# A change to a kernel

A Trainium2 kernel in raw Bass. Each change is traced through the code before it is run; then its result is given, and at the end why.

## The inputs

From the reference program:

~~~python
kernel_name = 'mk_metaformer_d2_conv_nhwc384_r4_b9c3c1'
~~~

The reference program's inputs, by name, type and shape:

~~~text
x: float32 [16, 32, 32, 96]
L0_conv_Wc: float32 [96, 96]
L0_conv_bc: float32 [96]
L0_conv_Wo: float32 [96, 96]
L0_conv_bo: float32 [96]
L0_conv_W1h: float32 [2, 96]
L0_conv_b1h: float32 [2]
L0_conv_W2h: float32 [1024, 8]
L0_conv_b2h: float32 [1024]
L0_conv_W1w: float32 [2, 96]
L0_conv_b1w: float32 [2]
L0_conv_W2w: float32 [1024, 8]
L0_conv_b2w: float32 [1024]
L0_ffn_gate_w: float32 [96, 4]
L0_ffn_gate_b: float32 [4]
L0_ffn_w1: float32 [4, 96, 384]
L0_ffn_b1: float32 [4, 384]
L0_ffn_w2: float32 [4, 384, 96]
L0_ffn_b2: float32 [4, 96]
L1_conv_W_in: float32 [96, 428]
L1_conv_W_conv: float32 [3, 3, 1, 224]
L1_conv_b_conv: float32 [224]
L1_conv_dt_bias: float32 [12]
L1_conv_A_log: float32 [12]
L1_conv_D_param: float32 [12]
L1_conv_gamma: float32 [192]
L1_conv_beta: float32 [192]
L1_conv_W_out: float32 [192, 96]
L1_ffn_gate_w: float32 [96, 4]
L1_ffn_gate_b: float32 [4]
L1_ffn_w1: float32 [4, 96, 384]
L1_ffn_b1: float32 [4, 384]
L1_ffn_w2: float32 [4, 384, 96]
L1_ffn_b2: float32 [4, 96]
~~~

## The kernel

This version passes the check below. Parts that the changes do not touch are left out, as marked.

~~~python
from contextlib import ExitStack
import concourse.bass as bass
from concourse import mybir
ALU = mybir.AluOpType
ACT = mybir.ActivationFunctionType
AX = mybir.AxisListType
F32 = mybir.dt.float32
F32R = mybir.dt.float32r
P = 128
IMG, SIDE, D = 16, 32, 96
PACK = P // SIDE
G = IMG // PACK
Q = 4
NQ = SIDE // Q
NT = G * NQ
BANK = 512
E0 = 2
SEG = 8
NV = 2 * D + 2 * E0
NEXP, HID = 4, 384
NC = NEXP * HID // P
CPE = HID // P
INNER, NH, HD, NS = 192, 12, 16, 16
CONV = INNER + 2 * NS
XB = CONV + NS
TAPS = 9
CENTRE = TAPS // 2
CONSTS = 4 * P + SIDE + 16
ARENA = 20000
RING = 6
LAG = RING - 1
SPLITS = [0, NC * P, NC * P + NC * D, NC * P + NC * D + 2 * BANK, NC * P + NC * D + (2 + RING) * BANK]
SPLITS.append(SPLITS[-1] + NEXP)
SLOTS = 2
CONVD = CONV + NH
PARTS = [0, 2 * SLOTS * Q * P, 3 * SLOTS * Q * P]
# ... lines 37 to 39 left out
SPLIT = max(SPLITS[-1], PARTS[-1])
POOL_CHUNKS = [1, 3, 5, 7, 9, 11]
HEAD, TAIL = 2 * Q, SIDE // 2
MIXC, FFNC, SSMC = 52, 26, 416
def need(eng, sem, count):
    if not isinstance(count, int) or count > 0:
        eng.wait_ge(sem, count)
def tiles(eng, tile):
    tile(0)
    tile(1)
    with eng.Fori(1, NT // 2 - 1) as pair:
        tile(pair * 2, 0)
        tile(pair * 2 + 1, 1)
    tile(NT - 2)
    tile(NT - 1)
class Chain:
    def __init__(self, eng, sem):
        self.eng, self.sem, self.base, self.n = eng, sem, 0, 0
    def done(self, ins):
        ins.then_inc(self.sem, 1)
        self.n += 1
    def wait(self):
        self.eng.wait_ge(self.sem, self.base + self.n)
    def link(self, ins):
        self.done(ins)
        self.wait()
    def enter(self, i, per):
        self.start = self.base + self.n
        self.base, self.n = i * per + self.start, 0
    def leave(self, rounds, per):
        assert self.n == per, (self.n, per)
        self.base, self.n = self.start + rounds * per, 0
def metaformer(nc, inp, out, stop=9):
    with ExitStack() as ctx:
        def sb(name, shape, dt=F32):
            return ctx.enter_context(nc.sbuf_tensor(name, shape, dt))
        def sem(name):
            return ctx.enter_context(nc.semaphore(name))
        ps = ctx.enter_context(nc.psum_tensor("ps", [P, 8, BANK], F32))
# ... lines 79 to 92 left out
        w1 = sb("w1", [D + 1, NC * P])
        w2 = sb("w2", [P, NC, D])
        b2 = sb("b2", [D, NEXP])
        gw = sb("gw", [D + 1, NEXP])
        xn = sb("xn", [P, SIDE, D])
        rounded = sb("rounded", [P, 2, SPLIT], F32R)
        w1r, w2r, xtr, hidr, gwr = (rounded[:, :, a:b] for a, b in zip(SPLITS[:-1], SPLITS[1:]))
        w2r = w2r.rearrange("p s (c d) -> p s c d", d=D)
        hidr = hidr.rearrange("p s (r n) -> p s r n", r=RING)
        xtr = xtr.rearrange("p s (t n) -> p s t n", t=2)
# ... lines 103 to 111 left out
        def part(*shape):
            n = 1
            for s in shape:
                n *= s
            ap = arena[:, top[0]:top[0] + n]
            top[0] += n
            assert top[0] <= ARENA, top[0]
            names = "abcd"[:len(shape)]
            if len(shape) == 1:
                return ap
            return ap.rearrange(f"p ({' '.join(names)}) -> p {' '.join(names)}", **dict(zip(names[1:], shape[1:])))
# ... lines 123 to 139 left out
        at = part(2, SIDE, SIDE)
# ... lines 141 to 189 left out
        b_apart = part(2, Q, P)
        ct = part(2, Q, SIDE)
        xdt = part(2, Q, NH, HD)
        xw = part(2, Q, NH, HD)
        xd = part(2, Q, NH, HD)
        g4 = part(2, BANK)
        rr = part(Q, NH, SIDE)
        spare = xn[:, 2 * Q:, :].rearrange("p a b -> p (a b)")
        b_rows, c_apart = (spare[:, n * 2 * Q * P:(n + 1) * 2 * Q * P].rearrange("p (k q t) -> p k q t", k=2, q=Q) for n in range(2))
        const_in, mix_in, ffn_in, x_in = sem("const_in"), sem("mix_in"), sem("ffn_in"), sem("x_in")
        ssm_in, x_out = sem("ssm_in"), sem("x_out")
        dve_chain, pool_chain, act_chain = sem("dve_chain"), sem("pool_chain"), sem("act_chain")
        ones_set, prep_pe, prep_done = sem("ones_set"), sem("prep_pe"), sem("prep_done")
        stage_end, waited = sem("stage_end"), sem("waited")
        var_ready, rstd_ready = sem("var_ready"), sem("rstd_ready")
        m_ln, m_b01_pe, m_b01_ev = sem("m_ln"), sem("m_b01_pe"), sem("m_b01_ev")
        m_v_pe, m_v_ev, m_yb, m_yt_pe, m_yt_ev = (sem(n) for n in ("m_v_pe", "m_v_ev", "m_yb", "m_yt_pe", "m_yt_ev"))
        m_z_pe, m_sub, m_exp, m_at, m_w_pe, m_w_add = (sem(n) for n in ("m_z_pe", "m_sub", "m_exp", "m_at", "m_w_pe", "m_w_add"))
        ffn_sems = []
        for l in range(2):
            ffn_sems.append({n: sem(f"f{l}_{n}") for n in (
                "ln", "xt_pe", "xt", "gate_pe", "gate_d", "tanh", "up", "gelu", "low", "low_pool", "down", "y_ev", "yt_pe", "comb")})
        s = {n: sem("s_" + n) for n in (
            "ln", "b0_pe", "b0_ev", "hi", "x3", "cv", "cv_th", "cv_ev", "z_pe", "z_th", "z_ev", "raw", "exp_dt", "a", "cs", "ex",
            "w", "folded", "bt", "apart", "r", "xdt", "xw", "xd", "d_pe", "l", "m", "y_pe", "y", "ds_pe", "s1", "state", "u", "gate", "o_pe", "o_add", "var_y", "rstd_y")}
        block = ctx.enter_context(nc.Block())
        def bank(b, n=1):
            return ps[:, b:b + n, :].rearrange("p a b -> p (a b)")
        def experts_due(t, c, lag):
            first, last = (isinstance(t, int) and t == n for n in (0, NT - 1))
            for before in (0, 1):
                e, n = divmod(c - lag + NC * before, CPE)
                if n == CPE - 1 and 0 <= e < NEXP and not (before and (first or c >= NC)):
                    yield before, e
        def layer_norm(dve, ch, src, dst, n, width, which_eps, count, ready, part=None, own=None):
            if part != 1:
                row_stats(dve, ch, src, n, width, which_eps, own or token_norm)
            if part == 0:
                return
            _, mom, _, has_rstd = own or token_norm
            dve.wait_ge(has_rstd, count)
            mo = mom[:, :, 0:n]
            for r in range(n):
                i = dve.tensor_scalar(dst(r), src(r), mo[:, 0, r:r + 1], mo[:, 5, r:r + 1], ALU.subtract, ALU.mult)
                if ready is not None and (r + 1) % Q == 0:
                    i.then_inc(ready, 1)
        token_norm = (stats, moments, var_ready, rstd_ready)
        y_norm = (stats_y, moments_y, s["var_y"], s["rstd_y"])
        def row_stats(dve, ch, src, n, width, which_eps, own):
            sums, mom, has_var, _ = own
            for r in range(n):
                i = dve.bn_stats(sums[:, r, :], src(r))
                ch.done(i)
            ch.wait()
            sv = sums[:, 0:n, :]
            mo = mom[:, :, 0:n]
            ch.done(dve.tensor_tensor(mo[:, 0, :], sv[:, :, 1], sv[:, :, 4], ALU.add))
            ch.done(dve.tensor_tensor(mo[:, 1, :], sv[:, :, 1], sv[:, :, 4], ALU.subtract))
            ch.link(dve.tensor_tensor(mo[:, 2, :], sv[:, :, 2], sv[:, :, 5], ALU.add))
            ch.done(dve.tensor_scalar(mo[:, 0, :], mo[:, 0, :], 0.5, None, ALU.mult))
# ... lines 250 to 252 left out
        def rstd(pool, n, count, own=None):
            _, mom, has_var, has_rstd = own or token_norm
            pool.wait_ge(has_var, count)
            pool.tensor_tensor(mom[:, 5, 0:n], mom[:, 4, 0:n], half_neg[:, 0:n], ALU.pow).then_inc(has_rstd, 1)
        LN_FFN0 = G
        LN_MIX1 = LN_FFN0 + NT
        LN_FFN1 = LN_MIX1 + NT
        def steps_of_rows(eng, step, enter=None, leave=None, weights=None):
            for r in range(-HEAD, TAIL):
                if r == 0 and weights:
                    weights()
                step(0, r)
            with eng.Fori(0, G - 1) as g:
                if enter:
                    enter(g)
                for r in range(TAIL, TAIL + SIDE):
                    step(g, r)
                if leave:
                    leave()
            for r in range(TAIL + SIDE * (G - 1), SIDE * G + TAIL):
                step(0, r)
        def row(g, r, lag):
            i = r - lag
            return i if not isinstance(g, int) or 0 <= i < G * SIDE else None
        def quad(g, r, lag):
            i = row(g, r, lag)
            return None if i is None or i % Q else i // Q
        T_AHEAD, U_LAG = 3, 11
        BETWEEN = (T_AHEAD + U_LAG) // Q + 1
        def before_t(g, k):
            return g * (3 * NQ) + (k + 2 * (max(0, k - (BETWEEN - 1)) if isinstance(g, int) else k - (BETWEEN - 1)))
        def before_u(g, c):
            return g * (3 * NQ) + (2 * c + (min(c + BETWEEN, NT) if isinstance(g, int) else c + BETWEEN))
        @block.sync
        def _(sp_):
            sp_.dma_start(consts[:, :], inp["consts"]).then_inc(const_in, 16)
            for g in range(G):
                if g:
                    sp_.wait_ge(x_in, 64 * g)
                for b in range(PACK):
                    sp_.dma_start(xr[b * SIDE:(b + 1) * SIDE, g, :, :],
                                  inp["x"][g * PACK + b].rearrange("h w d -> w h d")).then_inc(x_in, 16)
                if g == 0:
                    sp_.dma_start(wc[0:D, 0:D], inp["Wc"]).then_inc(mix_in, 16)
                    sp_.dma_start(wc[0:D, D:D + 1], inp["bc"]).then_inc(mix_in, 16)
                    sp_.dma_start(wo_t[0:D, :], inp["WoT"]).then_inc(mix_in, 16)
                    sp_.dma_start(bo[D:D + 1, :], inp["bo"]).then_inc(mix_in, 16)
                    sp_.dma_start(rhs0[0:D + 1, 2 * D:NV], inp["W1T"]).then_inc(mix_in, 16)
                    sp_.wait_ge(ones_set, 1)
                    for m in range(2):
                        for c in range(SEG):
                            sp_.dma_start(w2z[8 * c:8 * c + 8, m, c * P:(c + 1) * P], inp["W2T"][m, c]).then_inc(mix_in, 16)
                        sp_.dma_start(w2z[64:65, m, :], inp["b2z"][m]).then_inc(mix_in, 16)
            def ffn_weights(l):
                w = inp["ffn"][l]
                sp_.dma_start(w1[0:D, :].rearrange("p (e h) -> p e h", h=HID), w["w1"].rearrange("e d h -> d e h")).then_inc(ffn_in, 16)
                sp_.dma_start(w1[D:D + 1, :], w["b1"]).then_inc(ffn_in, 16)
                sp_.dma_start(w2[:, :, :], w["w2"].rearrange("e (c p) d -> p (e c) d", p=P)).then_inc(ffn_in, 16)
                sp_.dma_start(b2[:, :], w["b2T"]).then_inc(ffn_in, 16)
                sp_.dma_start(gw[0:D, :], w["gate_w"]).then_inc(ffn_in, 16)
                sp_.dma_start(gw[D:D + 1, :], w["gate_b"]).then_inc(ffn_in, 16)
            ffn_weights(0)
            if stop >= 3:
                sp_.wait_ge(stage_end, 1)
                sp_.dma_start(wz0[0:D, :, :], inp["Win_z"]).then_inc(ssm_in, 16)
                sp_.dma_start(wtap0[0:D, CENTRE, CONV:CONV + NH], inp["Win_dt"]).then_inc(ssm_in, 16)
                for n in range(2):
                    sp_.dma_start(wtap0[D + n:D + n + 1, CENTRE, CONV:CONV + NH], inp["dt_bias"]).then_inc(ssm_in, 16)
                sp_.dma_start(winx[0:D, :], inp["Win_x"]).then_inc(ssm_in, 16)
                for n in range(2):
                    sp_.dma_start(wtap0[D + n:D + n + 1, CENTRE, 0:CONV], inp["b_conv"]).then_inc(ssm_in, 16)
                sp_.dma_start(wcv[0:D, :, :], inp["W_conv"].partition_broadcast(D)).then_inc(ssm_in, 16)
                sp_.dma_start(a_log, inp["A_log"].partition_broadcast(P)).then_inc(ssm_in, 16)
                sp_.dma_start(d_par, inp["D_param"].partition_broadcast(P)).then_inc(ssm_in, 16)
                sp_.dma_start(gamma[0:D, :], inp["gamma"]).then_inc(ssm_in, 16)
                sp_.dma_start(beta[0:D, :], inp["beta"]).then_inc(ssm_in, 16)
                sp_.dma_start(wout[0:D, :, :], inp["W_out"]).then_inc(ssm_in, 16)
            if stop >= 4:
                sp_.wait_ge(stage_end, 2)
                ffn_weights(1)
            if stop < 4:
                sp_.wait_ge(stage_end, stop)
            sp_.wait_ge(ffn_in, 96)
            for g in range(G):
                if stop >= 4:
                    sp_.wait_ge(ffn_sems[1]["comb"], (g + 1) * NQ * NEXP)
                for b in range(PACK):
                    sp_.dma_start(out[g * PACK + b].rearrange("h w d -> w h d"),
                                  xr[b * SIDE:(b + 1) * SIDE, g, :, :]).then_inc(x_out, 16)
            if stop >= 4:
                sp_.wait_ge(stage_end, 4)
            sp_.wait_ge(x_out, 16 * IMG)
        @block.gpsimd
        def _(pool):
            ch = Chain(pool, pool_chain)
            def ffn(f, ln_before):
                def tile(t, par=None):
                    par = t % 2 if par is None else par
                    last = isinstance(t, int) and t == NT - 1
                    for n, c in enumerate(POOL_CHUNKS):
                        pool.wait_ge(f["gelu"], t * NC + (c + 1))
                        r = c % RING
                        pool.tensor_tensor(hidr[:, 1, r, :], hid[:, r, :], hidr[:, 0, r, :].bitcast(F32), ALU.subtract).then_inc(f["low_pool"], 1)
                        if n == 0 and not last:
                            rstd(pool, Q, t + (ln_before + 2))
                        if ln_before == LN_FFN0 and isinstance(t, int) and t == NT - 2:
                            fold(n)
                def fold(n):
                    if n == 0:
                        pool.wait_ge(ssm_in, 16 * 13)
                        ch.link(pool.tensor_scalar(winx[0:D, :], winx[0:D, :], 0.5, None, ALU.mult))
                        ch.done(pool.tensor_scalar(wz0[0:D, :, :], wz0[0:D, :, :], 0.5, None, ALU.mult))
                    for t in range(2 * n, min(2 * n + 2, TAPS)):
                        ch.done(pool.tensor_tensor(wtap0[0:D, t, 0:CONV], winx[0:D, :], wcv[0:D, t, :], ALU.mult))
                    if 2 * n < TAPS <= 2 * n + 2:
                        ch.wait()
                        pool.sem_inc(s["folded"], 1)
                rstd(pool, Q, ln_before + 1)
                tiles(pool, tile)
            ch.done(pool.memset(half_neg[:, :], -0.5))
            ch.link(pool.memset(yt[:, :, :], 1.0))
            pool.memset(w2z[:, :, :], 0.0).then_inc(ones_set, 1)
            with pool.Fori(0, G) as g:
                rstd(pool, SIDE, g + 1)
            if stop >= 2:
                ffn(ffn_sems[0], LN_FFN0)
            if stop >= 3:
                pool.wait_ge(stage_end, 2)
                edges = rounded[:, :, 0:PARTS[2]].rearrange("p s (a w) -> p s a w", w=SIDE).bitcast(F32)
                for w in (0, SIDE - 1):
                    ch.link(pool.memset(edges[:, :, :, w:w + 1], 0.0))
                ch.done(pool.memset(b_rows, 0.0))
                ch.link(pool.memset(xbc[:, :, :, CONV:XB], 0.0))
                pool.memset(rest[D:D + 2, :, :].bitcast(F32), 1.0).then_inc(ones_set, 1)
                pool.wait_ge(ones_set, 2)
                def steps_from(g, c, i):
                    if i == 0:
                        pool.wait_ge(s["a"], g * NQ + (c + 1))
                    need(pool, s["d_pe"], g * SIDE + (Q * c + i + 1 - Q))
                    pool.tensor_tensor(
                        rr[:, i, :, :], av[:, c % 2, i, :].unsqueeze(2).to_broadcast([P, NH, SIDE]),
                        tri.unsqueeze(1).to_broadcast([P, NH, SIDE]), ALU.mult).then_inc(s["r"], 1)
                def images_apart(g, c):
                    pool.wait_ge(s["bt"], g * NQ + (c + 1))
                    own = whole.rearrange("p (b n) -> p b n", b=PACK).unsqueeze(1)
                    def spread(dst, src, n):
                        dst = dst.rearrange("p q (b n) -> p q b n", b=PACK)[:, :, :, 0:n]
                        shape = [P, Q, PACK, n]
                        return pool.tensor_tensor(dst, src.unsqueeze(2).to_broadcast(shape), own[:, :, :, 0:n].to_broadcast(shape), ALU.mult)
                    spread(b_apart[:, c % 2], bt[:, :, :], SIDE)
                    spread(c_apart[:, c % 2], ct[:, c % 2], SIDE)
                    spread(b_rows[:, c % 2], xbc[:, c % 2, :, INNER:INNER + NS], NS).then_inc(s["apart"], 1)
                def scaled(c, dst, by, done):
                    xs = xbc[:, c % 2, :, 0:INNER].rearrange("p q (h e) -> p q h e", e=HD)
                    pool.tensor_tensor(dst[:, c % 2], xs, by.unsqueeze(3).to_broadcast([P, Q, NH, HD]), ALU.mult).then_inc(s[done], 1)
                def decayed(g, i):
                    pool.wait_ge(s["state"], g * SIDE + (i + 1))
                    if i % Q == 0:
                        pool.wait_ge(s["ex"], g * NQ + (i // Q + 1))
                    pool.tensor_tensor(st1[:, :, :], st[:, :, :],
                                       ex3[:, i // Q % 2, 2, i % Q, :].unsqueeze(2).to_broadcast([P, NH, HD]), ALU.mult).then_inc(s["s1"], 1)
                def step(g, r):
                    if (i := row(g, r, 6)) is not None:
                        decayed(g, i)
                    if (c := quad(g, r, 4)) is not None:
                        images_apart(g, c)
                        steps_from(g, c, 0)
                        scaled(c, xdt, dt[:, c % 2, :, :], "xdt")
                    if (c := quad(g, r, 5)) is not None:
                        steps_from(g, c, 1)
                        pool.wait_ge(s["w"], g * NQ + (c + 1))
                        scaled(c, xw, wdt[:, :, :], "xw")
                        scaled(c, xd, d_par.unsqueeze(1).to_broadcast([P, Q, NH]), "xd")
                    if (c := quad(g, r, 6)) is not None:
                        steps_from(g, c, 2)
                    if (c := quad(g, r, 7)) is not None:
                        steps_from(g, c, 3)
                    if (c := quad(g, r, 9)) is not None:
                        rstd(pool, Q, g * NQ + (c + 1), y_norm)
                    if (k := quad(g, r, -6)) is not None:
                        rstd(pool, Q, g * NQ + (LN_MIX1 + k + 1))
                steps_of_rows(pool, step)
            if stop >= 4:
                ffn(ffn_sems[1], LN_FFN1)
        @block.scalar
        def _(act):
            act.sem_inc(m_b01_ev, 2)
            with act.Fori(0, G) as g:
                def evacuate(k, dst):
                    act.wait_ge(m_b01_pe, g * (2 * NQ) + (k + 1))
                    act.copy(dst, bank(k % 2)[0:dst.shape[0], 0:dst.shape[1]]).then_inc(m_b01_ev, 1)
                evacuate(0, xt0[0:D, 0:BANK])
                for r in range(SIDE // 2):
                    q = r // 2 + 1
                    if r % 2 == 0 and q < NQ:
                        evacuate(q, xt0[0:D, q % 2 * BANK:(q % 2 + 1) * BANK])
                    act.wait_ge(m_v_pe, g * (SIDE // 2) + (r + 1))
                    act.copy(vc[:, 2 * r:2 * r + 2, :], bank(2 + r % 2).rearrange("p (a b) -> p a b", a=2)[:, :, 0:NV]).then_inc(m_v_ev, 1)
                act.wait_ge(m_yt_pe, g + 1)
                act.copy(yt[0:64, :, :], bank(4)[0:64, 0:2 * P].rearrange("p (a b) -> p a b", a=2)).then_inc(m_yt_ev, 1)
                for m in range(2):
                    act.wait_ge(m_sub, g * 2 + (m + 1))
                    act.activation(at[:, m, :, :], sc[:, :, :], ACT.Exp).then_inc(m_exp, 1)
                for q in range(NQ):
                    evacuate(NQ + q, oh[:, Q * q:Q * q + Q, :].rearrange("p a b -> p (a b)"))
            def ffn(f):
                def tile(t, par=None):
                    def y_out(t, e):
                        act.wait_ge(f["down"], t * NC + CPE * (e + 1))
                        need(act, f["yt_pe"], t * NEXP + (e - 1))
                        act.activation(yte[0:D, e % 2, :], bank(2 + e % 2)[0:D, :], ACT.Identity, bias=b2[:, e:e + 1]).then_inc(f["y_ev"], 1)
                    for c in range(NC):
                        act.wait_ge(f["up"], t * NC + (c + 1))
                        need(act, f["down"], t * NC + (c + 1 - RING))
                        act.activation(hidr[:, 0, c % RING, :], bank(c % 2), ACT.Gelu)
                        act.activation(hid[:, c % RING, :], bank(c % 2), ACT.Gelu).then_inc(f["gelu"], 1)
                        if c == 1:
                            act.wait_ge(f["gate_d"], t + 1)
                            act.activation(gth[:, :, :], gd[:, :, :], ACT.Tanh, scale=0.5).then_inc(f["tanh"], 1)
                        for before, e in experts_due(t, c, LAG + 1):
                            y_out(t - before, e)
                    if isinstance(t, int) and t == NT - 1:
                        for c in range(NC, 2 * NC):
                            for before, e in experts_due(t, c, LAG + 1):
                                y_out(t, e)
                tiles(act, tile)
            if stop >= 2:
                act.wait_ge(stage_end, 1)
                act.wait_ge(ffn_in, 16 * 6)
                ffn(ffn_sems[0])
            if stop >= 3:
                act.wait_ge(ssm_in, 16 * 13)
# ... lines 485 to 487 left out
                def spread(g, k):
                    act.wait_ge(s["b0_pe"], before_t(g, k) + 1)
                    act.copy(x3[0:D, 0, 0, k % SLOTS, :], bank(0)[0:D, :]).then_inc(s["hi"], 1)
                def moved(dst, src, side):
                    dst, src = (a.rearrange("p s (a w) -> p s a w", w=SIDE) for a in (dst, src))
                    to, frm = (slice(1, SIDE), slice(0, SIDE - 1)) if side < 0 else (slice(0, SIDE - 1), slice(1, SIDE))
                    return act.copy(dst[:, :, :, to], src[:, :, :, frm].bitcast(F32))
                third = [slice(n * SIDE, (n + 1) * SIDE) for n in range(4)]
                def shift_most(g, k):
                    act.wait_ge(s["b0_ev"], before_t(g, k) + 2)
                    moved(x3[0:D, :, 1, k % SLOTS, :], x3[0:D, :, 0, k % SLOTS, :], -1)
                    moved(x3[third[3], :, 0, k % SLOTS, :], x3[third[0], :, 0, k % SLOTS, :], 1)
                def shift_rest(g, k):
                    here = x3[:, :, 0, k % SLOTS, :]
                    moved(x3[third[3], :, 1, k % SLOTS, :], here[third[1]], 1)
                    for n, half in enumerate((0, 1, 0)):
                        ins = moved(rest[third[n], k % SLOTS, :].unsqueeze(1), here[third[2], half:half + 1], 1)
                    ins.then_inc(s["x3"], 1)
                def conv_tanh(g, i):
                    act.wait_ge(s["cv"], g * SIDE + (i + 1))
                    need(act, s["cv_ev"], g * SIDE + i)
                    act.activation(th[:, 0:CONV], bank(1 + i % 2)[:, 0:CONV], ACT.Tanh).then_inc(s["cv_th"], 1)
                def decays(g, c):
                    act.wait_ge(s["cs"], g * NQ + (c + 1))
                    act.activation(ex3[:, c % 2, :, :, :].rearrange("p a b c -> p (a b c)"), bank(7)[:, 0:3 * Q * NH], ACT.Exp).then_inc(s["ex"], 1)
                def pair_decay(g, i):
                    act.wait_ge(s["d_pe"], g * SIDE + (i + 1))
                    act.activation(ll[:, i % 2, :, :].rearrange("p a b -> p (a b)"), bank(4)[:, 0:NH * SIDE], ACT.Exp).then_inc(s["l"], 1)
                def z_tanh(g, q, n):
                    act.wait_ge(s["z_pe"], g * (2 * NQ) + (2 * q + n + 1))
                    need(act, s["z_ev"], g * (2 * NQ) + (2 * q + n))
                    act.activation(thz[0:D, :], bank(3)[0:D, :], ACT.Tanh).then_inc(s["z_th"], 1)
                def affine(g, c, n):
                    act.wait_ge(s["b0_pe"], before_u(g, c) + (n + 1))
                    act.activation(g4[0:D, n, :], bank(0)[0:D, :], ACT.Identity, bias=beta[0:D, n:n + 1], scale=gamma[0:D, n:n + 1]).then_inc(s["b0_ev"], 1)
# ... lines 523 to 547 left out
            if stop >= 4:
                act.wait_ge(stage_end, 3)
                act.wait_ge(ffn_in, 16 * 12)
                ffn(ffn_sems[1])
        @block.tensor
        def _(pe):
# ... lines 554 to 556 left out
            def apart():
                pe.sem_inc(waited, 1)
                held[0] += G
            pe.matmul(bank(5)[0:D + 1, 0:D], wc[0:D, 0:D + 1], wo_t[0:D, :], start=True, stop=True).then_inc(prep_pe, 1)
            pe.wait_ge(prep_done, 1)
            with pe.Fori(0, G) as g:
                def bank01(k):
                    pe.wait_ge(m_b01_ev, g * (2 * NQ) + (k + 1))
                def to_columns(q):
                    pe.wait_ge(m_ln, g * NQ + (q + 1))
                    bank01(q)
                    for i in range(Q):
                        ins = pe.transpose(bank(q % 2)[0:D, i * P:(i + 1) * P], xn[:, Q * q + i, :], ident)
                    ins.then_inc(m_b01_pe, 1)
# ... lines 571 to 594 left out
                for m in range(2):
                    pe.wait_ge(m_at, g * 2 + (m + 1))
                    for q in range(NQ):
# ... lines 598 to 602 left out
                        for i in range(Q):
                            w = Q * q + i
                            for b in range(PACK):
                                pb = slice(b * SIDE, (b + 1) * SIDE)
                                val = vh[pb, w, :] if m == 0 else vc[pb, w, 0:D]
                                ins = pe.matmul(bank(2 * m + q % 2)[pb, i * D:(i + 1) * D], at[pb, m, :, w], val, start=True, stop=True)
                        ins.then_inc(m_b01_pe if m == 0 else m_w_pe, 1)
            def product(dst, left, right, start=True, stop=True):
                pe.matmul(dst, left[0], right[0], start=start, stop=False)
                pe.matmul(dst, left[1], right[0], start=False, stop=False)
                return pe.matmul(dst, left[0], right[1], start=False, stop=stop)
            def halves(a):
                return a[:, 0], a[:, 1]
            def ffn(f):
                def x_in_columns(t):
                    pe.wait_ge(f["ln"], t + 1)
                    need(pe, f["xt"], t)
                    for i in range(Q):
                        ins = pe.transpose(bank(4)[0:D, i * P:(i + 1) * P], xn4[:, i, :], ident)
                    ins.then_inc(f["xt_pe"], 1)
                def y_in_rows(t, e):
                    pe.wait_ge(f["y_ev"], t * NEXP + (e + 1))
                    need(pe, f["comb"], t * NEXP + (e - 1))
                    for i in range(Q):
                        ins = pe.transpose(bank(6 + e % 2)[:, i * D:(i + 1) * D], yte[0:D, e % 2, i * P:(i + 1) * P], ident[0:D, 0:D])
                    ins.then_inc(f["yt_pe"], 1)
                def up(t, par, c):
                    need(pe, f["gelu"], t * NC + (c - 1))
                    product(bank(c % 2), halves(w1r[0:D + 1, :, c * P:(c + 1) * P]), halves(xtr[0:D + 1, :, par, :])).then_inc(f["up"], 1)
                def down(t, c):
                    e, n = divmod(c, CPE)
                    if n == 0:
                        need(pe, f["y_ev"], t * NEXP + (e - 1))
                    mine = [x for x in range(NC) if (x in POOL_CHUNKS) == (c in POOL_CHUNKS)]
                    pe.wait_ge(f["low_pool" if c in POOL_CHUNKS else "low"], t * len(mine) + (mine.index(c) + 1))
                    product(bank(2 + e % 2)[0:D, :], halves(w2r[:, :, c, :]), halves(hidr[:, :, c % RING, :]), n == 0, n == CPE - 1).then_inc(f["down"], 1)
                def tile(t, par=None):
                    first, last = (isinstance(t, int) and t == n for n in (0, NT - 1))
                    par = t % 2 if par is None else par
                    if first:
                        x_in_columns(t)
                    pe.wait_ge(f["xt"], t + 1)
                    for c in range(2 * NC if last else NC):
                        if c < NC:
                            up(t, par, c)
                        if c == 0:
                            for i in range(Q):
                                ins = product(bank(5)[:, i * NEXP:(i + 1) * NEXP], halves(xtr[0:D + 1, :, par, i * P:(i + 1) * P]), halves(gwr[0:D + 1, :, :]))
                            ins.then_inc(f["gate_pe"], 1)
                        if LAG <= c < NC + LAG:
                            down(t, c - LAG)
                        elif c < LAG and not first:
                            down(t - 1, NC + c - LAG)
                        if c == 5 and not last:
                            x_in_columns(t + 1)
                        for before, e in experts_due(t, c, LAG + 2):
                            y_in_rows(t - before, e)
                tiles(pe, tile)
            if stop >= 2:
                pe.wait_ge(stage_end, 1)
                ffn(ffn_sems[0])
            if stop >= 3:
                def to_columns(g, k):
                    pe.wait_ge(s["ln"], g * NQ + (k + 1))
                    pe.wait_ge(s["b0_ev"], before_t(g, k) + 1)
                    for i in range(Q):
                        ins = pe.transpose(bank(0)[0:D, i * P:(i + 1) * P], xn[:, k % 2 * Q + i, :], ident)
                    ins.then_inc(s["b0_pe"], 1)
                def conv(g, i):
                    h = i % SIDE
                    if h == 0:
                        pe.wait_ge(s["x3"], g * NQ + (i // Q + 1))
                    if h % Q == Q - 1 and h < SIDE - 1:
                        pe.wait_ge(s["x3"], g * NQ + (i // Q + 2))
                    need(pe, s["cv_ev"], g * SIDE + (i - 1))
                    rows = [y for y in (0, -1, 1) if 0 <= h + y < SIDE]
                    dst = bank(1 + i % 2)
                    for y in rows:
                        slot = (h + y) // Q % SLOTS
                        tokens = slice((h + y) % Q * P, ((h + y) % Q + 1) * P)
                        c = CONV if y else CONVD
                        for n in range(2):
                            w = CONV if n else c
                            for x_part, w_part in ((0, 0), (0, 1), (1, 0)):
                                pe.matmul(dst[:, 0:w], x3[:, x_part, n, slot, tokens], wtap[:, w_part, n, y + 1, 0:w],
                                          start=(y == 0 and n == x_part == w_part == 0), stop=False)
                        k = D if y else D + 2
                        ins = pe.matmul(dst[:, 0:c], rest[0:k, slot, tokens], wrest[0:k, y + 1, 0:c], start=False, stop=(y == rows[-1]))
                    ins.then_inc(s["cv"], 1)
                def z_columns(g, q, n):
                    need(pe, s["z_ev"], g * (2 * NQ) + (2 * q + n))
                    if n == 0:
                        need(pe, s["o_add"], g * NQ + (q - 2))
                    product(bank(3)[0:D, :], halves(wz[0:D, :, n, :]), halves(x3[0:D, :, 0, q % SLOTS, :])).then_inc(s["z_pe"], 1)
                def sums(g, c):
                    pe.wait_ge(s["a"], g * NQ + (c + 1))
                    a = av[:, c % 2, :, :].rearrange("p a b -> p (a b)")
                    for n, w in enumerate((upto, later, whole)):
                        ins = pe.matmul(bank(7)[:, n * Q * NH:(n + 1) * Q * NH], w, a, start=True, stop=True)
                    ins.then_inc(s["cs"], 1)
                def pairs(g, i):
                    c = i // Q
                    need(pe, s["m"], g * SIDE + i)
                    if i % Q == 0:
                        pe.wait_ge(s["apart"], g * NQ + (c + 1))
                    pe.matmul(bank(4)[:, NH * SIDE:NH * SIDE + SIDE], b_apart[:, c % 2, i % Q, :], ct[:, c % 2, i % Q, :], start=True, stop=True)
                    pe.wait_ge(s["r"], g * SIDE + (i + 1))
                    pe.matmul(bank(4)[:, 0:NH * SIDE], later, rr[:, i % Q, :, :].rearrange("p a b -> p (a b)"), start=True, stop=True).then_inc(s["d_pe"], 1)
# ... lines 711 to 726 left out
                def u_columns(g, c, n):
                    pe.wait_ge(s["u"], g * NQ + (c + 1))
                    pe.wait_ge(s["b0_ev"], before_u(g, c) + (n + 1))
                    for i in range(Q):
                        ins = pe.transpose(bank(0)[0:D, i * P:(i + 1) * P], u4[:, i, n * D:(n + 1) * D], ident)
                    ins.then_inc(s["b0_pe"], 1)
                def project(g, c):
                    pe.wait_ge(s["gate"], g * NQ + (c + 1))
                    last = 2 * (c + 3)
                    pe.wait_ge(s["z_ev"], g * (2 * NQ) + (min(last, 2 * NT) if isinstance(g, int) else last))
                    for i in range(Q):
                        for n in range(2):
                            ins = pe.matmul(bank(3)[:, i * D:(i + 1) * D], g4[0:D, n, i * P:(i + 1) * P], wout[0:D, n, :], start=(n == 0), stop=(n == 1))
                    ins.then_inc(s["o_pe"], 1)
# ... lines 741 to 745 left out
                    if (q := quad(g, r, 4)) is not None:
                        z_columns(g, q, 0)
                    if (q := quad(g, r, 5)) is not None:
                        z_columns(g, q, 1)
                    if (k := quad(g, r, -T_AHEAD)) is not None:
                        to_columns(g, k)
                    if (i := row(g, r, 6)) is not None:
                        scan(g, i)
                    if (c := quad(g, r, 5)) is not None:
                        sums(g, c)
                    if (c := quad(g, r, U_LAG)) is not None:
                        u_columns(g, c, 1)
                    if (c := quad(g, r, 14)) is not None:
                        project(g, c)
                    if (i := row(g, r, 5)) is not None:
                        pairs(g, i)
                steps_of_rows(pe, step, weights=lambda: pe.wait_ge(prep_done, 2))
            if stop >= 4:
                pe.wait_ge(stage_end, 3)
                ffn(ffn_sems[1])
            pe.wait_ge(waited, held[0])
        def split(dve, ch, src, dst):
            ch.link(dve.tensor_copy(dst[:, 0], src))
            return dve.tensor_tensor(dst[:, 1], src, dst[:, 0].bitcast(F32), ALU.subtract)
        def mixer1(dve, ch):
            dve.wait_ge(ssm_in, 16 * 13)
            dve.wait_ge(act_chain, 1)
            ch.done(dve.tensor_scalar(neg_a, a_exp, -1.0, None, ALU.mult))
            ch.done(dve.tensor_scalar(wtap0[D:D + 2, CENTRE, 0:CONV], wtap0[D:D + 2, CENTRE, 0:CONV], 0.5, None, ALU.mult))
            def conv_silu(g, i):
                b = bank(1 + i % 2)
                dve.wait_ge(s["cv_th"], g * SIDE + (i + 1))
                ch.done(dve.tensor_copy(dtr[:, i // Q % 2, i % Q, :], b[:, CONV:CONV + NH]))
                dve.scalar_tensor_tensor(xbc[:, i // Q % 2, i % Q, 0:CONV], th[:, 0:CONV], 1.0, b[:, 0:CONV], ALU.add, ALU.mult).then_inc(s["cv_ev"], 1)
            def weigh(g, c):
                dve.wait_ge(s["ex"], g * NQ + (c + 1))
                dve.tensor_tensor(wdt[:, :, :], dt[:, c % 2, :, :], ex3[:, c % 2, 1, :, :], ALU.mult).then_inc(s["w"], 1)
            def attend(g, i):
                dve.wait_ge(s["l"], g * SIDE + (i + 1))
                ch.link(dve.tensor_tensor(gmk, bank(4)[:, NH * SIDE:NH * SIDE + SIDE], tri, ALU.mult))
                dve.tensor_tensor(mm[:, i % 2, :, :], ll[:, i % 2, :, :], gmk.unsqueeze(1).to_broadcast([P, NH, SIDE]), ALU.mult).then_inc(s["m"], 1)
            def gather(g, i):
                c, j = i // Q, i % Q
                y = yy[:, c % 2, j, :].rearrange("p (h e) -> p h e", e=HD)
                heads = bank(5)[:, 0:2 * INNER].rearrange("p (a h e) -> p a h e", a=2, e=HD)
# ... lines 791 to 795 left out
                if i % SIDE == SIDE - 1:
                    dve.memset(st[:, :, :], 0.0).then_inc(s["state"], 1)
                else:
                    dve.tensor_tensor(st[:, :, :], st1[:, :, :], bank(6)[:, 0:INNER].rearrange("p (h e) -> p h e", e=HD), ALU.add).then_inc(s["state"], 1)
                if j == 0:
# ... lines 801 to 804 left out
            def time_steps_begin(g, q):
                x = flat(dtr[:, q % 2, :, :])
                ch.wait()
                dve.scalar_tensor_tensor(sp[:, 0, :], x, -1.0, x, ALU.mult, ALU.max).then_inc(s["raw"], 1)
                ch.done(dve.tensor_scalar(sp[:, 5, :], x, 0.0, None, ALU.max))
                dve.wait_ge(s["cv_ev"], g * SIDE + (Q * q + Q))
                ch.done(dve.transpose(bt[:, :, :], xbc[:, q % 2, :, INNER:INNER + SIDE]))
                dve.transpose(ct[:, q % 2, :, :], xbc[:, q % 2, :, INNER + NS:INNER + NS + SIDE]).then_inc(s["bt"], 1)
            def time_steps(g, q):
# ... lines 814 to 824 left out
                dve.tensor_tensor(av[:, q % 2, :, :], dt[:, q % 2, :, :], neg_a.unsqueeze(1).to_broadcast([P, Q, NH]), ALU.mult).then_inc(s["a"], 1)
            def low(g, k):
                dve.wait_ge(s["hi"], g * NQ + (k + 1))
                dve.tensor_tensor(x3[0:D, 1, 0, k % SLOTS, :], bank(0)[0:D, :], x3[0:D, 0, 0, k % SLOTS, :].bitcast(F32), ALU.subtract).then_inc(s["b0_ev"], 1)
            def z_silu(g, q, n):
                dve.wait_ge(s["z_th"], g * (2 * NQ) + (2 * q + n + 1))
                need(dve, s["gate"], g * NQ + (q - 1))
                dve.scalar_tensor_tensor(szt[0:D, q % 2, n, :], thz[0:D, :], 1.0, bank(3)[0:D, :], ALU.add, ALU.mult).then_inc(s["z_ev"], 1)
            def gate(g, c):
                dve.wait_ge(s["b0_ev"], before_u(g, c) + 3)
                dve.wait_ge(s["z_ev"], g * (2 * NQ) + (2 * c + 2))
                ch.done(dve.tensor_tensor(g4[0:D, 0, :], g4[0:D, 0, :], szt[0:D, c % 2, 0, :], ALU.mult))
                dve.tensor_tensor(g4[0:D, 1, :], g4[0:D, 1, :], szt[0:D, c % 2, 1, :], ALU.mult).then_inc(s["gate"], 1)
            def quad_rows(g, k):
                group = g + k // NQ
                return xr[:, group, k % NQ * Q:(k % NQ + 1) * Q, :]
            def add_output(g, c):
                dve.wait_ge(s["o_pe"], g * NQ + (c + 1))
                rows = quad_rows(g, c)
                dve.tensor_tensor(rows, rows, bank(3)[:, 0:Q * D].rearrange("p (a b) -> p a b", b=D), ALU.add).then_inc(s["o_add"], 1)
            def norm_y(g, c, part):
                if part == 0:
                    ch.wait()
                layer_norm(dve, ch, lambda n: yy[:, c % 2, n, :], lambda n: u4[:, n, :], Q, INNER, 1e-5, g * NQ + (c + 1), s["u"], part, y_norm)
            def norm_x(g, k, part):
                layer_norm(dve, ch, lambda n: quad_rows(g, k)[:, n, :], lambda n: xn[:, k % 2 * Q + n, :], Q, D, 1e-6, g * NQ + (LN_MIX1 + k + 1), s["ln"], part)
# ... lines 851 to 907 left out
        def _(dve):
# ... lines 909 to 918 left out
            def normalise(g):
                dve.wait_ge(x_in, g * 64 + 64)
                layer_norm(dve, ch, lambda r: xr[:, g, r, :], lambda r: xn[:, r, :], SIDE, D, 1e-6, g + 1, m_ln)
            def group(g):
# ... lines 923 to 928 left out
                for m in range(2):
                    z = bank(6 - 2 * m, 2).rearrange("p (i j) -> p i j", j=SIDE)
                    dve.wait_ge(m_z_pe, g * 2 + (m + 1))
                    ch.link(dve.tensor_reduce(row_max, z, AX.X, ALU.max))
                    dve.tensor_tensor(sc[:, :, :], z, row_max.unsqueeze(2).to_broadcast([P, SIDE, SIDE]), ALU.subtract).then_inc(m_sub, 1)
                    dve.wait_ge(m_exp, g * 2 + (m + 1))
                    ch.link(dve.tensor_reduce(row_sum, at[:, m, :, :], AX.X, ALU.add))
# ... lines 936 to 955 left out
            def ffn(f, ln_before):
                def token_rows(t):
                    return xr[:, :, :, :].rearrange("p g h d -> p (g h) d").rearrange("p (t q) d -> p t q d", q=Q)[:, t, :, :]
                def norm(t, part):
                    layer_norm(dve, ch, lambda r: token_rows(t)[:, r, :], lambda r: xn4[:, r, :], Q, D, 1e-5, t + (ln_before + 1), f["ln"], part)
                def combine(t, par, e):
                    dve.wait_ge(f["yt_pe"], t * NEXP + (e + 1))
                    need(dve, f["comb"], t * NEXP + e)
                    for i in range(Q):
                        row = token_rows(t)[:, i, :]
                        ins = dve.scalar_tensor_tensor(row, bank(6 + e % 2)[:, i * D:(i + 1) * D], gm[:, par, i, e:e + 1], row, ALU.mult, ALU.add)
                    ins.then_inc(f["comb"], 1)
                def over(a):
                    return a.unsqueeze(2).to_broadcast([P, Q, NEXP])
                def gate_distance(t):
                    sco = bank(5)[:, 0:Q * NEXP].rearrange("p (a b) -> p a b", b=NEXP)
                    dve.wait_ge(f["gate_pe"], t + 1)
                    ch.link(dve.tensor_reduce(gcol[:, 0, :], sco, AX.X, ALU.max))
                    dve.tensor_tensor(gd[:, :, :], sco, over(gcol[:, 0, :]), ALU.subtract).then_inc(f["gate_d"], 1)
                def gate_rank(t):
                    dve.wait_ge(f["gate_d"], t + 1)
                    other = gd[:, :, :].unsqueeze(2).to_broadcast([P, Q, NEXP, NEXP])
                    own = gd[:, :, :].unsqueeze(3).to_broadcast([P, Q, NEXP, NEXP])
                    ch.done(dve.tensor_tensor(gcmp[:, :, :, :], other, own, ALU.is_gt))
                    ch.link(dve.tensor_tensor(geq[:, :, :, :], other, own, ALU.is_equal))
                    ch.link(dve.tensor_tensor(geq[:, :, :, :], geq[:, :, :, :], lower.unsqueeze(1).to_broadcast([P, Q, NEXP, NEXP]), ALU.mult))
                    ch.link(dve.tensor_tensor(gcmp[:, :, :, :], gcmp[:, :, :, :], geq[:, :, :, :], ALU.add))
                    ch.done(dve.tensor_reduce(gmask[:, :, :], gcmp[:, :, :, :], AX.X, ALU.add))
                def gate_exp(t):
                    dve.wait_ge(f["tanh"], t + 1)
                    ch.link(dve.tensor_scalar(gn[:, :, :], gth[:, :, :], -1.0, 1.0, ALU.mult, ALU.add))
                    ch.link(dve.reciprocal(gn[:, :, :], gn[:, :, :]))
                    ch.link(dve.scalar_tensor_tensor(ge[:, :, :], gth[:, :, :], 1.0, gn[:, :, :], ALU.add, ALU.mult))
                    ch.done(dve.tensor_reduce(gcol[:, 1, :], ge[:, :, :], AX.X, ALU.add))
                    ch.link(dve.scalar_tensor_tensor(gn[:, :, :], gmask[:, :, :], 2.0, ge[:, :, :], ALU.is_lt, ALU.mult))
                def gate_weights(t, par):
                    ch.link(dve.tensor_reduce(gcol[:, 2, :], gn[:, :, :], AX.X, ALU.add))
                    ch.link(dve.scalar_tensor_tensor(gcol[:, 3, :], gcol[:, 1, :], 1e-9, gcol[:, 2, :], ALU.mult, ALU.add))
                    ch.link(dve.reciprocal(gcol[:, 0, :], gcol[:, 3, :]))
                    ch.done(dve.tensor_tensor(gm[:, par, :, :], gn[:, :, :], over(gcol[:, 0, :]), ALU.mult))
                def columns(t, par):
                    dve.wait_ge(f["xt_pe"], t + 1)
                    need(dve, f["up"], t * NC - NC)
                    split(dve, ch, bank(4)[0:D, :], xtr[0:D, :, par, :]).then_inc(f["xt"], 1)
                def tile(t, par=None):
                    first, last = (isinstance(t, int) and t == n for n in (0, NT - 1))
                    par = t % 2 if par is None else par
                    if not isinstance(t, int):
                        ch.enter(t - 2, FFNC)
                    for c in range(2 * NC if last else NC):
                        if c < NC and c not in POOL_CHUNKS:
                            dve.wait_ge(f["gelu"], t * NC + (c + 1))
                            r = c % RING
                            dve.tensor_tensor(hidr[:, 1, r, :], hid[:, r, :], hidr[:, 0, r, :].bitcast(F32), ALU.subtract).then_inc(f["low"], 1)
                        if c == 0:
                            gate_distance(t)
                            if not last:
                                norm(t + 1, 0)
                        if c == 2:
                            gate_rank(t)
                            if not last:
                                norm(t + 1, 1)
                        if c == 6:
                            gate_exp(t)
                            gate_weights(t, par)
                        if c == 7 and not last:
                            columns(t + 1, 1 - par)
                        for before, e in experts_due(t, c, LAG + 3):
                            if e == 0:
                                ch.wait()
                            combine(t - before, 1 - par if before else par, e)
                    if not isinstance(t, int):
                        if par == 0:
                            assert ch.n == FFNC, ch.n
                            ch.base, ch.n = ch.start, 0
                        else:
                            ch.leave(NT - 4, FFNC)
                dve.wait_ge(stage_end, 1 if ln_before == LN_FFN0 else 3)
                dve.wait_ge(ffn_in, 96 if ln_before == LN_FFN0 else 192)
                ch.done(dve.memset(xtr[D:D + 1, 0, :, :].bitcast(F32), 1.0))
                ch.done(dve.memset(xtr[D:D + 1, 1, :, :].bitcast(F32), 0.0))
                ch.done(split(dve, ch, w1[:, :], w1r[0:D + 1]))
                ch.done(split(dve, ch, w2[:, :, :], w2r))
                ch.link(split(dve, ch, gw[:, :], gwr[0:D + 1]))
                norm(0, 0)
                norm(0, 1)
                columns(0, 0)
                tiles(dve, tile)
                dve.wait_ge(f["comb"], NT * NEXP)
            dve.sem_inc(stage_end, 1)
            if stop >= 2:
                ffn(ffn_sems[0], LN_FFN0)
                dve.sem_inc(stage_end, 1)
            if stop >= 3:
                mixer1(dve, ch)
                dve.sem_inc(stage_end, 1)
            if stop >= 4:
                ffn(ffn_sems[1], LN_FFN1)
                dve.sem_inc(stage_end, 1)
_INPUTS = ["consts", "x", "Wc", "bc", "WoT", "bo", "W1T", "W2T", "b2z", "Win_z", "Win_dt", "dt_bias", "Win_x", "b_conv",
           "W_conv", "A_log", "D_param", "gamma", "beta", "W_out"]
_FFN = ["w1", "b1", "w2", "b2T", "gate_w", "gate_b"]
def kernel(**inputs):
    import numpy as np
    import concourse.bacc as bacc
# ... lines 1061 to 1063 left out
    one = k // SIDE == l // SIDE
# ... lines 1065 to 1067 left out
    def mixing(w):
        return w.reshape(SEG, P, SEG).transpose(0, 2, 1)
    w_in = a["L1_conv_W_in"]
    arrays = {
# ... lines 1072 to 1083 left out
    for n in range(2):
        w = {x: a[f"L{n}_ffn_{x}"] for x in ("w1", "b1", "w2", "b2", "gate_w", "gate_b")}
        arrays |= {f"{n}_w1": w["w1"], f"{n}_b1": w["b1"].reshape(1, NEXP * HID), f"{n}_w2": w["w2"], f"{n}_b2T": w["b2"].T,
                   f"{n}_gate_w": w["gate_w"], f"{n}_gate_b": w["gate_b"].reshape(1, NEXP)}
    arrays = {f"in_{x}": np.ascontiguousarray(v) for x, v in arrays.items()}
    nc = bacc.Bacc("TRN2", target_bir_lowering=False, num_devices=1)
    aps = {x: nc.dram_tensor(x, v.shape, mybir.dt.from_np(v.dtype), kind="ExternalInput").ap() for x, v in arrays.items()}
    out = nc.dram_tensor("out", (IMG, SIDE, SIDE, D), F32, kind="ExternalOutput").ap()
# ... lines 1092 to 1094 left out
    r = run_bass_kernel_spmd(nc, [arrays], core_ids=[0])
    return r.results[0]["out"]
~~~

## The check

Each version is built for the chip and then run in the instruction-level simulator with its race detector on. The run must end, and the outputs must be finite and agree with the reference within bounds. A version can fail by a data race, a semaphore race, a deadlock, NaN or inf, wrong values, a read of memory that it has not written, or a refusal by the build. The simulator fills memory that was never written with NaN and refuses most reads of bytes that still belong to an earlier tile. The race detector takes semaphore waits and drains, with what follows from them, as order. Queue order serves between TensorE's matmuls and transposes, except in the row-tile case below; on another engine it does not order a compute instruction's write after an earlier compute instruction's read, whatever the distance. It also counts as data races, when nothing orders them, two engines on one PSUM bank and 32-partition quadrant, reads included; two matmuls from different row tiles of one tiling mode into one bank and quadrant; and two Pool instructions in which different Q7 cores both read or both write the same 16 partitions, the cores being counted from each operand's start partition. A wait on an engine's compute instruction covers its earlier compute instructions. Most reads of SBUF or PSUM bytes last written under another tensor's name are refused, padding included.

## Change 1, to the kernel above

~~~diff
--- before.py
+++ after.py
@@ -208,7 +208,7 @@
         ffn_sems = []
         for l in range(2):
             ffn_sems.append({n: sem(f"f{l}_{n}") for n in (
-                "ln", "xt_pe", "xt", "gate_pe", "gate_d", "tanh", "up", "gelu", "low", "low_pool", "down", "y_ev", "yt_pe", "comb")})
+                "parts", "ln", "xt_pe", "xt", "gate_pe", "gate_d", "tanh", "up", "gelu", "low", "low_pool", "down", "y_ev", "yt_pe", "comb")})
         s = {n: sem("s_" + n) for n in (
             "ln", "b0_pe", "b0_ev", "hi", "x3", "cv", "cv_th", "cv_ev", "z_pe", "z_th", "z_ev", "raw", "exp_dt", "a", "cs", "ex",
             "w", "folded", "bt", "apart", "r", "xdt", "xw", "xd", "d_pe", "l", "m", "y_pe", "y", "ds_pe", "s1", "state", "u", "gate", "o_pe", "o_add", "var_y", "rstd_y")}
@@ -283,6 +283,9 @@
             return g * (3 * NQ) + (k + 2 * (max(0, k - (BETWEEN - 1)) if isinstance(g, int) else k - (BETWEEN - 1)))
         def before_u(g, c):
             return g * (3 * NQ) + (2 * c + (min(c + BETWEEN, NT) if isinstance(g, int) else c + BETWEEN))
+        def split(eng, ch, src, dst):
+            ch.link(eng.tensor_copy(dst[:, 0], src))
+            return eng.tensor_tensor(dst[:, 1], src, dst[:, 0].bitcast(F32), ALU.subtract)
         @block.sync
         def _(sp_):
             sp_.dma_start(consts[:, :], inp["consts"]).then_inc(const_in, 16)
@@ -345,6 +348,13 @@
         @block.gpsimd
         def _(pool):
             ch = Chain(pool, pool_chain)
+            def ffn_parts(l):
+                pool.wait_ge(ffn_in, 96 * (l + 1))
+                ch.link(pool.memset(xtr[D:D + 1, 0, :, :].bitcast(F32), 1.0))
+                ch.link(pool.memset(xtr[D:D + 1, 1, :, :].bitcast(F32), 0.0))
+                ch.link(split(pool, ch, w1[:, :], w1r[0:D + 1]))
+                ch.link(split(pool, ch, gw[:, :], gwr[0:D + 1]))
+                split(pool, ch, w2[:, :, :], w2r).then_inc(ffn_sems[l]["parts"], 1)
             def ffn(f, ln_before):
                 def tile(t, par=None):
                     par = t % 2 if par is None else par
@@ -375,6 +385,7 @@
             with pool.Fori(0, G) as g:
                 rstd(pool, SIDE, g + 1)
             if stop >= 2:
+                ffn_parts(0)
                 ffn(ffn_sems[0], LN_FFN0)
             if stop >= 3:
                 pool.wait_ge(stage_end, 2)
@@ -433,6 +444,9 @@
                         rstd(pool, Q, g * NQ + (LN_MIX1 + k + 1))
                 steps_of_rows(pool, step)
             if stop >= 4:
+                pool.wait_ge(s["cv"], G * SIDE)
+                pool.wait_ge(s["z_pe"], 2 * NT)
+                ffn_parts(1)
                 ffn(ffn_sems[1], LN_FFN1)
         @block.scalar
         def _(act):
@@ -657,6 +671,7 @@
                             x_in_columns(t + 1)
                         for before, e in experts_due(t, c, LAG + 2):
                             y_in_rows(t - before, e)
+                pe.wait_ge(f["parts"], 1)
                 tiles(pe, tile)
             if stop >= 2:
                 pe.wait_ge(stage_end, 1)
@@ -764,9 +779,6 @@
                 pe.wait_ge(stage_end, 3)
                 ffn(ffn_sems[1])
             pe.wait_ge(waited, held[0])
-        def split(dve, ch, src, dst):
-            ch.link(dve.tensor_copy(dst[:, 0], src))
-            return dve.tensor_tensor(dst[:, 1], src, dst[:, 0].bitcast(F32), ALU.subtract)
         def mixer1(dve, ch):
             dve.wait_ge(ssm_in, 16 * 13)
             dve.wait_ge(act_chain, 1)
@@ -1031,12 +1043,6 @@
                         else:
                             ch.leave(NT - 4, FFNC)
                 dve.wait_ge(stage_end, 1 if ln_before == LN_FFN0 else 3)
-                dve.wait_ge(ffn_in, 96 if ln_before == LN_FFN0 else 192)
-                ch.done(dve.memset(xtr[D:D + 1, 0, :, :].bitcast(F32), 1.0))
-                ch.done(dve.memset(xtr[D:D + 1, 1, :, :].bitcast(F32), 0.0))
-                ch.done(split(dve, ch, w1[:, :], w1r[0:D + 1]))
-                ch.done(split(dve, ch, w2[:, :, :], w2r))
-                ch.link(split(dve, ch, gw[:, :], gwr[0:D + 1]))
                 norm(0, 0)
                 norm(0, 1)
                 columns(0, 0)
~~~

### Trace

1. The diff, hunk by hunk.
- Hunk 1 adds a semaphore `parts` to each of the two `ffn_sems` sets.
- Hunk 2 moves `split` above the engine blocks; its engine argument is now named `eng`.
- Hunk 3 adds `ffn_parts(l)` on Pool: wait on `ffn_in`, two memsets of `xtr[D:D + 1]`, splits of `w1`, `gw`, `w2` into `w1r`, `gwr`, `w2r` (all views of `rounded`), chain `pool_chain`, last instruction raises `parts`.
- Hunk 4 calls `ffn_parts(0)` after Pool's `Fori(0, G)` of `rstd`.
- Hunk 5 calls `ffn_parts(1)` after waits on `s["cv"]` (128) and `s["z_pe"]` (64).
- Hunk 6 makes PE wait `parts >= 1` before its FFN tiles.
- Hunk 7 deletes the old `split`.
- Hunk 8 deletes the `ffn_in` wait, memsets and splits from DVE.

2. Layout of `rounded`, per half. NC = 12. SPLITS = [0, 1536, 2688, 3712, 6784, 6788]: `w1r` 0..1536, `w2r` 1536..2688, `xtr` 2688..3712, `hidr` 3712..6784, `gwr` 6784..6788. PARTS starts [0, 2048, 3072]; `edges = rounded[:, :, 0:PARTS[2]]` shows the mixer's buffers share this tensor. `wtap`, `wz`, `wrest` presumably follow, but lines 37 to 39 and 103 to 111 are left out.

3. Are the operands legal on Pool? All are SBUF; none is PSUM. Pool already writes the float32r `hidr[:, 1, r, :]` with the same subtract and `.bitcast(F32)` input. The memset at partition 96 has the form of `pool.memset(rest[D:D + 2, :, :].bitcast(F32), 1.0)`. New is `tensor_copy` from F32 to F32R on Pool; the Trainium skill does not say whether Pool rounds to float32r. If it does not, the low half is zero or small. A refusal is a small open risk.

4. Pool neighbours. Each instruction in `ffn_parts` but the last is `ch.link`ed, so the next waits for completion. Before the first memset (partition 96 counted from core 0): the last `rstd(pool, SIDE, 4)` writes `mom[:, 5, 0:n]` on all 128 partitions, raising `rstd_ready`, and Pool does not wait on it. The memset `xtr[D:D + 1, 0, :, :]` starts at partition 96, so by the check's count (from each operand's start partition) core 0 writes partition 96. The `rstd` starts at partition 0, so core 6 writes partitions 96..111.

5. Is that pair ordered? Pool code between them: `rstd` ends with `.then_inc(has_rstd, 1)`; next comes `pool.wait_ge(ffn_in, 96)`; then the memset. `ffn_in` is raised by DMAs issued early on SP, after the `x_in` waits, with no dependence on `rstd`. The Trainium skill, "GPSIMD Engine Reference", states that consecutive Pool instructions are no barrier between Q7 cores: a core starts the next instruction once its own share is done. The check names exactly this: different Q7 cores both writing the same 16 partitions. Nothing orders the fourth `rstd` before the memset.

6. How the passing code treats the same kind of write. `ch.link(pool.memset(xbc[:, :, :, CONV:XB], 0.0))` precedes the `rest[D:D + 2]` memset, and `pool.wait_ge(ones_set, 2)` follows it, so both sides are fenced by Pool waits on its own completions. In `ffn_parts` the side after is fenced by `ch.link`; the side before has no wait on an earlier Pool instruction. The tensors differ (`moments` against `rounded`), but the rule as given counts partitions, not bytes. This is a race on every schedule.

7. Second call. Before `ffn_parts(1)`, the last Pool steps run r up to 143. `rstd(..., y_norm)` with lag 9 fires last at i = 124, r = 133; `decayed` at i = 127, r = 133; `steps_from(g, c, 3)` at r = 131. So the last Pool instruction is the y `rstd`, count 32, on all partitions. The waits are `cv >= 128` (last conv) and `z_pe >= 64` (q = 31, r = 129), plus `ffn_in >= 192`. `ffn_weights(1)` follows `stage_end >= 2` only. PE's `z_columns(31, 1)` at step 129 comes before the step-133 `rstd` in dependence, so it cannot cover it. The same unfenced pair recurs.

8. Write after read on `rounded` for l = 1. PE readers of `x3` and `rest`: `conv` and `z_columns`; the two waits cover the last of each, and TensorE completes matmuls in order. ACT reads and writes `x3` in `shift_most` and `shift_rest`; the last raises `x3` to 32, and conv at h = 27 of the last group waits `i // Q + 2`, that is 32 in total. DVE `low` precedes `shift_most` through `b0_ev`. These close. Whether `wout` or other mixer parts sit in the overwritten columns is not printed.

9. For l = 0, `ffn_parts(0)` runs before `stage_end >= 1`. Any use of `rounded` by the first mixer would race; the printed mixer lines use `xt0`, `vc`, `at`, `oh`, whose allocation, but for the line of `at`, is left out, so no claim is made.

10. Waits removed from DVE. `ffn_in`: DVE no longer reads `w1`, `w2`, `gw`; ACT keeps its own wait for `b2`. DVE's `columns(0, 0)` writes `xtr[0:D]` while Pool writes row 96: disjoint partitions. The chain loses eight `done` calls outside the loop; `FFNC` counts only inside tiles, and `start` is taken from `base + n`, so it holds.

11. Overwrite of `w1`, `w2`, `gw` by `ffn_weights(1)` after `stage_end >= 2`: Pool's reads end with `parts`, PE waits on it, and `comb` reaching 128 follows from PE. A wait on Pool's last split covers the earlier ones. Closed.

12. PE reads of `w1r`, `w2r`, `gwr`, row 96 of `xtr`: all after `pe.wait_ge(f["parts"], 1)`, one increment per set. After the last unlinked split comes `rstd`, both starting at partition 0, same cores on the same partitions. No deadlock: `ffn_in >= 96` needs only SP; DVE's `norm(0, 1)` needs Pool's `rstd`, which follows `ffn_parts`, which needs nothing from DVE.

13. Weighing. The fault certain on every schedule is step 5: the memset at partition 96 on core 0 unordered against the preceding full-width `rstd` write. It is met at `ffn_parts(0)`, before the repeat in step 7. A build refusal of the float32r copy on Pool, or an overlap in unprinted lines, are lesser possibilities. The forecast is a data race.

Verdict before the run: it fails with a data race (chance of passing: 22 in 100).

### Result

The version failed with a data race.

~~~text
RaceCondition: Serialization hazard (Pool instruction with Q7 core 6 writing SBUF partitions 96-111 then Pool instruction with Q7 core 0 writing SBUF partitions 96-111): the earlier instruction is Pool instruction #15 and engine Pool is only synchronized with Pool instructions through #13 when the current instruction issues; two Q7 cores both reading, or both writing, the same 16 SBUF partitions at the same time can corrupt data and hang the Pool engine (seen on trn2 hardware). Make the Pool engine wait for the earlier instruction's completion before it issues the current one.
Earlier instruction:
I-160 :  PL TensorTensor wait:S[var_ready]>=R[Pool_tmp_157] out=[dt.float32@moments_set+160:[[192, 128], [1, 32]]] in=[dt.float32@moments_set+128:[[192, 128], [1, 32]], dt.float32@half_neg_set:[[32, 128], [1, 32]]] op=AluOpType.pow  update:S[rstd_ready]++1
Current instruction:
I-164 :  PL Memset wait:S[ffn_in]>=96 out=[dt.float32@rounded_set+1305984:[[13576, 1], [1, 1024]]] mode=Const constant=1065353216  update:S[pool_chain]++1
~~~

## Trying a fix

Steps 4 and 5 found it: #15 is the `rstd` write of `moments_set` (core 6), I-164 the `xtr[D:D + 1, 0]` memset (core 0), both on partitions 96-111. Pool must wait for `rstd_ready` at G; step 7's repeat needs `s["rstd_y"]` at NT.

~~~diff
--- before.py
+++ after.py
@@ -386,4 +386,5 @@
                 rstd(pool, SIDE, g + 1)
             if stop >= 2:
+                pool.wait_ge(rstd_ready, G)
                 ffn_parts(0)
                 ffn(ffn_sems[0], LN_FFN0)
@@ -447,4 +448,5 @@
                 pool.wait_ge(s["cv"], G * SIDE)
                 pool.wait_ge(s["z_pe"], 2 * NT)
+                pool.wait_ge(s["rstd_y"], NT)
                 ffn_parts(1)
                 ffn(ffn_sems[1], LN_FFN1)
~~~

The four `rstd` calls of the loop raise `rstd_ready` to exactly G, and the 32 calls with `y_norm` raise `s["rstd_y"]` to NT, the last being Pool's final instruction before the second call. Both waits count only earlier Pool work, so they cannot deadlock. The remaining risk is a use of `rounded` by the first mixer in unprinted lines, or the rounding of Pool's copy to F32R. Neither looks likely, so a pass is favoured. Chance of passing: 77 in 100.

The patched version passed the check.

The run confirms that the two waits order the memset after the `rstd` on the path checked; the patched version was not run on a chip. They cure the fault and give up only the overlap of Pool's last `rstd` with what follows. The wait on `s["rstd_y"]` was not tested alone, so its need rests on step 7. "Pool must wait" is too strong: the two memsets could also be moved off Pool. The forecast guessed at left-out lines about `rounded`.

## Why change 1 failed

Two Q7 cores must not both read, or both write, the same 16 partitions unordered, whatever the tensors. The rule is the check's; the Trainium skill, "GPSIMD Engine Reference", agrees that consecutive Pool instructions are no barrier between cores. On trn2 such a meeting has been seen to corrupt data and hang the engine; whether it occurs depends on timing. Before the change these memsets ran on VectorE, outside this rule.

The trace in hindsight. Step 5 decided it, with step 4's core count. Step 12's "`ffn_in >= 96` needs only SP" is false: SP waits for `ones_set >= 1` before it issues `ffn_weights(0)`, and Pool raises that before its first `rstd`, so no deadlock follows. Step 12's "which needs nothing from DVE" is true of `ffn_parts(0)` only: `ffn_parts(1)` waits on `ffn_in >= 192`, whose DMAs follow DVE's `stage_end`, and on `s["cv"]`, which needs DVE's `cv_ev`; DVE gives both before its second `ffn`, so no deadlock follows. Step 7's repeat was not run to a report; the patched version puts a wait before it. The patched version keeps all the Pool splits and memsets, which settles step 3's refusal doubt and, for the simulator, the overlaps in steps 8 and 9 that rested on left-out lines.

To carry over. When an instruction moves onto Pool, compare the start partitions of its operands with those of the Pool instructions before and after it. Where different Q7 cores would both read, or both write, the same 16 partitions, the later instruction must be ordered after the completion of the earlier one. A wait on a DMA semaphore does not do this when the DMA does not itself depend on the earlier instruction.
